# A change to a kernel

A Trainium2 kernel in raw Bass. Each change is traced through the code before it is run; then its result is given, and at the end why.

## The kernel

This version passes the check below. Lines that stand in the diff are not repeated here, as marked.

~~~python
from contextlib import ExitStack
import concourse.bass as bass
from concourse import mybir
F32 = mybir.dt.float32
F32R = mybir.dt.float32r
I32 = mybir.dt.int32
U32 = mybir.dt.uint32
ALU = mybir.AluOpType
ACT = mybir.ActivationFunctionType
P = 128
SUB = 128
UNIT = 2 * SUB
HOT = (0, 5, 9, 10, 11, 13, 17)
# ... lines 14 to 20 stand in the diff
ZP = NPAIR // ZCH
# ... lines 22 to 31 stand in the diff
    for a in range(NF):
        for b in range(a + 1, NF):
            at[a, b] = k
            k += 1
    return [at[min(ORDER[n], ORDER[m]), max(ORDER[n], ORDER[m])] for n in range(NF) for m in range(n + 1, NF)]
def pair_runs():
    runs, at = [], 0
    for n in range(NF - 1):
        m, left = n, NF - 1 - n
        while left:
            k = min(left, ZP - at % ZP)
            runs.append((n, m, at // ZP, at % ZP, k))
            at, m, left = at + k, m + k, left - k
    return runs
RUNS = pair_runs()
# ... lines 47 to 52 stand in the diff
    B, D = dense.shape
# ... lines 54 to 60 stand in the diff
    TP = tables[HOT[0]].shape[0] // NCH
    assert TP * NCH == tables[HOT[0]].shape[0] and D == P
    HC = NCH // 2
    PIECES = 2 * NHOT
    scratch = nc.dram_tensor("gram_scratch", [2, NF - 1, NF - 1, UNIT], F32, kind="Internal").ap()
    with ExitStack() as ctx:
        def sb(name, shape, dt=F32):
            return ctx.enter_context(nc.sbuf_tensor(name, shape, dt))
        def ps(name, shape, dt=F32):
            return ctx.enter_context(nc.psum_tensor(name, shape, dt))
        def sem(name):
            return ctx.enter_context(nc.semaphore(name))
# ... lines 73 to 95 stand in the diff
        ident_zero, ident_ready, rownum_ready = sem("ident_zero"), sem("ident_ready"), sem("rownum_ready")
        pad_ready = sem("pad_ready")
        w_loaded = sem("w_loaded")
        w1_merged = sem("w1_merged")
# ... lines 100 to 106 stand in the diff
        turned_ready, turned_taken = sem("turned_ready"), sem("turned_taken")
        onehot_ready, onehot_used = sem("onehot_ready"), sem("onehot_used")
        sum_ready, sum_taken = sem("sum_ready"), sem("sum_taken")
        quads_ready, quads_taken_v, quads_taken_s = sem("quads_ready"), sem("quads_taken_v"), sem("quads_taken_s")
        gram_stored = sem("gram_stored")
        z_loaded = [sem("z_loaded0"), sem("z_loaded1")]
        y_free = sem("y_free")
        def stage(t):
            per_buffer = SUB * SLOT // (NCH * D)
# ... lines 116 to 165 stand in the diff
                sp.dma_start(stage(t), tables[HOT[t]].rearrange("(p c) d -> p (c d)", c=NCH)).then_inc(staged[t], 16)
            sp.dma_start(w1[:, 0, :], W1[0:P, :]).then_inc(w_loaded, 16)
            sp.dma_start(w1_tail[:, :], W1[P + NPAIR:2 * P + NPAIR, :]).then_inc(w_loaded, 16)
            sp.dma_start(w1[0:ZP, 1:1 + ZCH, :], W1[P:P + NPAIR, :].rearrange("(c p) n -> p c n", p=ZP)
                         ).then_inc(w_loaded, 16)
            sp.dma_start(w2[:, :, :], W2.rearrange("(c p) n -> p c n", p=P)).then_inc(w_loaded, 16)
# ... lines 172 to 182 stand in the diff
            pool.wait_ge(ident_zero, 1)
            nc.gpsimd.affine_select(out=ident[:, :], in_=ident[:, :], compare_op=ALU.not_equal, fill=1.0, base=0,
# ... lines 185 to 301 stand in the diff
            nc.vector.memset(feats[:, 0:2, :, NF:SLOT], 0.0).then_inc(pad_ready, 1)
            for t in range(NHOT):
                dve.wait_ge(hi_ready, t + 1)
                nc.vector.tensor_tensor(hot_lo[0:TP, t, :, :].rearrange("p c d -> p (c d)"), stage(t),
                                        hot_hi[0:TP, t, :, :].rearrange("p c d -> p (c d)").bitcast(F32),
# ... lines 307 to 397 stand in the diff
    import concourse.bacc as bacc
    from concourse.bass_utils import run_bass_kernel_spmd as run
    nc = bacc.Bacc("TRN2", target_bir_lowering=False, num_devices=1)
    arrays = {}
    def given(name, a):
        a = np.ascontiguousarray(a)
        arrays[name] = a
        return nc.dram_tensor(name, a.shape, mybir.dt.from_np(a.dtype), kind="ExternalInput").ap()
    B = inputs["r_dense_features"].shape[0]
    dense = given("dense", inputs["r_dense_features"])
    ids = given("ids", inputs["ids"])
    ids_by_table = given("ids_by_table", np.asarray(inputs["ids"]).T[list(HOT)])
    tables = [given(f"table{t}", inputs[f"tbl_{t}"]) for t in range(NTAB)]
    W1 = np.asarray(inputs["W_top1"])
    order = list(range(P)) + pair_rows() + list(range(P + NPAIR, 2 * P + NPAIR))
    W1 = given("W1", W1[order])
    W2 = given("W2", inputs["W_top2"])
    b1, b2, W3 = (given(n, np.asarray(inputs[n]).reshape(-1, P).T) for n in ("b_top1", "b_top2", "W_top3"))
    out = nc.dram_tensor("out", [B, 1], F32, kind="ExternalOutput").ap()
    dlrm(nc, dense, ids, ids_by_table, tables, W1, b1, W2, b2, W3, out)
    return run(nc, [arrays], core_ids=[0]).results[0]["out"]
~~~

## The check

Each version is built for the chip and then run in the instruction-level simulator with its race detector on. The run must end, and the outputs must be finite and agree with the reference within bounds. A version can fail by a data race, a semaphore race, a deadlock, NaN or inf, wrong values, a read of memory that it has not written, or a refusal by the build. The simulator fills memory that was never written with NaN and refuses most reads of bytes that still belong to an earlier tile. The race detector takes semaphore waits and drains, with what follows from them, as order. Queue order serves between TensorE's matmuls and transposes, except in the row-tile case below; on another engine it does not order a compute instruction's write after an earlier compute instruction's read, whatever the distance. It also counts as data races, when nothing orders them, two engines on one PSUM bank and 32-partition quadrant, reads included; two matmuls from different row tiles of one tiling mode into one bank and quadrant; and two Pool instructions in which different Q7 cores both read or both write the same 16 partitions, the cores being counted from each operand's start partition. A wait on an engine's compute instruction covers its earlier compute instructions. Most reads of SBUF or PSUM bytes last written under another tensor's name are refused, padding included.

## Change 1, to the kernel above

~~~diff
--- before.py
+++ after.py
@@ -14,7 +14,7 @@
 NTAB = 26
 NF = NTAB + 1
 COLD = tuple(t for t in range(NTAB) if t not in HOT)
-ORDER = (0,) + tuple(1 + t for t in COLD) + tuple(1 + t for t in HOT)
+ORDER = tuple(1 + t for t in COLD) + (0,) + tuple(1 + t for t in HOT)
 NCOLD, NHOT = len(COLD), len(HOT)
 NPAIR = NF * (NF - 1) // 2
 ZCH = 3
@@ -22,10 +22,14 @@
 PB = 4
 BATCHES = [list(range(k, min(k + PB, NCOLD + 1))) for k in range(0, NCOLD + 1, PB)]
 NB = len(BATCHES)
+DENSE = NCOLD
+COLD_IN = [len([f for f in b if f != DENSE]) for b in BATCHES]
 SLOT = 32
 QUADS = SUB // 4
 GQ = 8
 GB = QUADS // GQ
+STEP = ("T0 G0 G1 L0 T1 G2 G3 T2 L1 L2 T3 G4 G5 T4 G6 G7 T5 L3 L4 T6 L5 D0 H0 T7 H1 H2 H3 "
+        "T8 L6 H4 H5 T9 H6").split()
 LOW = NF // 2
 def pair_rows():
     at, k = {}, P
@@ -47,6 +51,14 @@
 def reached(eng, semaphore, value):
     if not isinstance(value, int) or value > 0:
         eng.wait_ge(semaphore, value)
+def items(kinds):
+    return [(x[0], int(x[1:])) for x in STEP if x[0] in kinds]
+def sum_items(kinds):
+    n, out = 0, []
+    for kind, k in items(kinds):
+        out.append((kind, k, n))
+        n += kind in "LDH"
+    return out
 def settle(eng, passed):
     eng.sem_inc(passed, 1)
 def dlrm(nc, dense, ids, ids_by_table, tables, W1, b1, W2, b2, W3, out):
@@ -54,7 +66,9 @@
     H1, H2 = W2.shape
     O1, O2 = H1 // P, H2 // P
     NU = B // UNIT
-    GROUPS = O1 + O2 + 1
+    GROUPS = 1 + O1 + O2 + 1
+    assert items("T") == [("T", k) for k in range(2 * NB)] and items("G") == [("G", k) for k in range(2 * GB)]
+    assert items("L") == [("L", k) for k in range(NHOT)] and items("DH") == [("D", 0)] + [("H", k) for k in range(GROUPS - 1)]
     CH = {t: -(-tables[t].shape[0] // P) for t in HOT}
     assert len(set(CH.values())) == 1
     NCH = CH[HOT[0]]
@@ -73,23 +87,26 @@
         ident = sb("ident", [P, P])
         row_number = sb("row_number", [P, NCH])
         w1 = sb("w1", [P, 1 + ZCH, H1])
-        w1_tail = sb("w1_tail", [P, H1])
         w2 = sb("w2", [P, O1, H2])
         w3 = sb("w3", [P, O2])
         bias1 = sb("bias1", [P, O1])
         bias2 = sb("bias2", [P, O2])
         hot_hi = sb("hot_hi", [P, NHOT, NCH, D], F32R)
         hot_lo = sb("hot_lo", [P, NHOT, NCH, D], F32R)
-        ids_sb = sb("ids_sb", [P, 2, 2, NTAB], I32)
+        all_ids = sb("all_ids", [P, 2 * NU, NTAB], I32)
+        ids_now = sb("ids_now", [P, 2, NTAB], I32)
         rows = sb("rows", [P, 2, 1 + NCOLD, D])
         hot_ids = sb("hot_ids", [P, NHOT, UNIT], I32)
-        onehot = sb("onehot", [P, 2, HC, UNIT], F32R)
+        onehot = sb("onehot", [P, 2, 2, HC, UNIT], F32R)
         feats = sb("feats", [P, 4, SUB, SLOT])
         gram = sb("gram", [P, NF - 1, SUB])
         z = sb("z", [P, 2, ZCH, UNIT])
+        dense_rows = sb("dense_rows", [P, 2, D])
+        dense_t = sb("dense_t", [P, UNIT])
         h1 = sb("h1", [P, O1, UNIT])
         h2 = sb("h2", [P, O2, UNIT])
         y = sb("y", [1, UNIT])
+        w1_tail = h1[:, :, :].rearrange("p c n -> p (c n)")[:, 0:H1]
         turned = ps("turned", [P, 2, PB, P])
         sums = ps("sums", [P, 2, 2 * UNIT])
         quads = ps("quads", [P, 2, GQ, P])
@@ -100,7 +117,8 @@
         staged = [sem(f"staged{t}") for t in range(NHOT)]
         hi_ready, hot_ready = sem("hi_ready"), sem("hot_ready")
         sp_passed, pool_passed = sem("sp_passed"), sem("pool_passed")
-        ids_loaded = [sem("ids_loaded0"), sem("ids_loaded1")]
+        ids_loaded, ids_ready = sem("ids_loaded"), sem("ids_ready")
+        mlp_dense_loaded = sem("mlp_dense_loaded")
         dense_loaded = [sem(f"dense_loaded{a}") for a in range(2)]
         rows_loaded = [[sem(f"rows_loaded{a}_{k}") for k in range(NB)] for a in range(2)]
         hot_ids_loaded = sem("hot_ids_loaded")
@@ -116,50 +134,52 @@
             at = t % per_buffer * NCH * D
             return feats[0:TP, 2 + t // per_buffer, :, :].rearrange("p s f -> p (s f)")[:, at:at + NCH * D]
         def sums_before(u):
+            if isinstance(u, int) and u == 0:
+                return NHOT
             return 2 * NHOT + (NHOT + GROUPS) * (u - 1)
         def features(q, first, count):
             return feats[:, q, :, first:first + count].rearrange("p s f -> p f s")
         block = ctx.enter_context(nc.Block())
         @block.sync
         def _(sp):
-            def load_ids(u, par):
+            def load_hot_ids(u):
                 reached(sp, onehot_ready, PIECES * u)
                 settle(sp, sp_passed)
                 sp.dma_start(hot_ids[0:TP, :, :],
                              ids_by_table[0:NHOT, bass.ds(u * UNIT, UNIT)].unsqueeze(0).to_broadcast([TP, NHOT, UNIT])
                              ).then_inc(hot_ids_loaded, 16)
-                for k in range(NB):
-                    for a in range(2):
-                        reached(sp, rows_loaded[a][k], 16 * sum(f > 0 for f in BATCHES[k]) * (u - 1))
-                    settle(sp, sp_passed)
-                sp.dma_start(ids_sb[:, par, :, :],
-                             ids[bass.ds(u * UNIT, UNIT), :].rearrange("(a p) f -> p a f", p=P)
-                             ).then_inc(ids_loaded[par], 16)
             def load_dense(u, a):
-                reached(sp, turned_ready, 2 * NB * u - 2 * NB + a * NB + 1)
+                reached(sp, turned_ready, 2 * NB * u - 2 * NB + (a + 1) * NB)
                 settle(sp, sp_passed)
-                sp.dma_start(rows[:, a, 0, :], dense[bass.ds(u * UNIT + a * SUB, SUB), :]
+                sp.dma_start(rows[:, a, DENSE, :], dense[bass.ds(u * UNIT + a * SUB, SUB), :]
                              ).then_inc(dense_loaded[a], 16)
-            def step(u, par, j, more):
-                if more:
-                    load_ids(u + 1, 1 - par)
-                if not isinstance(u, int) or u > 0:
+            def load_mlp_dense(u, sums_made):
+                sp.wait_ge(sum_ready, sums_made)
+                settle(sp, sp_passed)
+                sp.dma_start(dense_rows[:, :, :], dense[bass.ds(u * UNIT, UNIT), :].rearrange("(a p) d -> p a d", p=P)
+                             ).then_inc(mlp_dense_loaded, 16)
+            def step(u, par, first=False, last=False):
+                if not first:
+                    load_mlp_dense(u - 1, sums_before(u))
+                if not last:
+                    load_hot_ids(u + 1)
+                if not first:
                     sp.wait_ge(sum_ready, sums_before(u))
-                    settle(sp, sp_passed)
                 for a in range(2):
-                    if more:
-                        load_dense(u + 1, a)
-                    reached(sp, quads_taken_v, 2 * GB * u + (a + 1) * GB)
-                    reached(sp, quads_taken_s, 2 * GB * u + (a + 1) * GB)
+                    sp.wait_ge(quads_taken_v, 2 * GB * u + (a + 1) * GB)
+                    sp.wait_ge(quads_taken_s, 2 * GB * u + (a + 1) * GB)
                     settle(sp, sp_passed)
                     for n0, n1 in ((0, LOW), (LOW, NF - 1)):
                         sp.dma_start(scratch[par, n0:n1, n0:, a * SUB:(a + 1) * SUB], gram[n0:n1, n0:, :]
                                      ).then_inc(gram_stored, 16)
+                    if not last:
+                        load_dense(u + 1, a)
                 sp.wait_ge(gram_stored, 64 * u + 64)
                 settle(sp, sp_passed)
-                for n, m, c, p, k in RUNS:
+                for n, m, c, p, k in RUNS[::2] if last else RUNS:
                     sp.dma_start(z[p:p + k, par, c, :], scratch[par, n, m:m + k, :]).then_inc(z_loaded[par], 16)
-            load_ids(0, 0)
+            sp.dma_start(all_ids[:, :, :], ids.rearrange("(t p) f -> p t f", p=P)).then_inc(ids_loaded, 16)
+            load_hot_ids(0)
             load_dense(0, 0)
             load_dense(0, 1)
             for t in range(NHOT):
@@ -172,11 +192,12 @@
             sp.dma_start(w3[:, :], W3).then_inc(w_loaded, 16)
             sp.dma_start(bias1[:, :], b1).then_inc(w_loaded, 16)
             sp.dma_start(bias2[:, :], b2).then_inc(w_loaded, 16)
-            step(0, 0, 0, True)
+            step(0, 0, first=True)
             with sp.Fori(0, (NU - 2) // 2) as i:
-                step(2 * i + 1, 1, i, True)
-                step(2 * i + 2, 0, i + 1, True)
-            step(NU - 1, 1, NU // 2 - 1, False)
+                step(2 * i + 1, 1)
+                step(2 * i + 2, 0)
+            step(NU - 1, 1, last=True)
+            load_mlp_dense(NU - 1, sums_before(NU - 1) + 1)
         @block.gpsimd
         def _(pool):
             nc.gpsimd.memset(ident[:, :], 0.0).then_inc(ident_zero, 1)
@@ -185,117 +206,130 @@
                                     pattern=[[-1, P]], channel_multiplier=1).then_inc(ident_ready, 1)
             nc.gpsimd.iota(row_number[:, :], pattern=[[1, NCH]], base=0, channel_multiplier=NCH,
                            allow_small_or_imprecise_dtypes=True).then_inc(rownum_ready, 1)
-            def step(u, par, j):
-                reached(pool, ids_loaded[par], 16 * j + 16)
-                settle(pool, pool_passed)
+            def step(u):
                 for a in range(2):
+                    for k in range(NB):
+                        reached(pool, rows_loaded[a][k], 16 * COLD_IN[k] * u)
+                    nc.gpsimd.tensor_copy(ids_now[:, a, :], all_ids[:, bass.ds(2 * u + a, 1), :].squeeze(1)
+                                          ).then_inc(ids_ready, 1)
+                    pool.wait_ge(ids_ready, 2 * u + a + 1)
+                    settle(pool, pool_passed)
                     for k, batch in enumerate(BATCHES):
                         reached(pool, turned_ready, 2 * NB * u - 2 * NB + a * NB + k + 1)
                         settle(pool, pool_passed)
                         for f in batch:
-                            if f == 0:
+                            if f == DENSE:
                                 continue
-                            t = COLD[f - 1]
+                            t = COLD[f]
                             nc.gpsimd.indirect_dma_start(
                                 out=rows[:, a, f, :], out_offset=None, in_=tables[t],
-                                in_offset=bass.IndirectOffsetOnAxis(ap=ids_sb[:, par, a, t:t + 1].bitcast(U32), axis=0),
+                                in_offset=bass.IndirectOffsetOnAxis(ap=ids_now[:, a, t:t + 1].bitcast(U32), axis=0),
                             ).then_inc(rows_loaded[a][k], 16)
-            step(0, 0, 0)
-            with pool.Fori(0, (NU - 2) // 2) as i:
+            pool.wait_ge(ids_loaded, 16)
+            step(0)
+            with pool.Fori(1, NU) as u:
+                step(u)
+        @block.tensor
+        def _(pe):
+            def transposes(u, k):
+                a, b = k // NB, k % NB
+                if DENSE in BATCHES[b]:
+                    pe.wait_ge(dense_loaded[a], 16 * u + 16)
+                pe.wait_ge(rows_loaded[a][b], 16 * COLD_IN[b] * (u + 1))
+                reached(pe, turned_taken, 2 * NB * u + k - 1)
+                for n, f in enumerate(BATCHES[b]):
+                    last = nc.tensor.transpose(turned[:, k % 2, n, :], rows[:, a, f, :], ident[:, :])
+                last.then_inc(turned_ready, 1)
+            def lookup(u, par, t, n, bank):
+                reached(pe, sum_taken, n - 1)
+                for c2 in range(2):
+                    pe.wait_ge(onehot_ready, PIECES * u + 2 * t + c2 + 1)
+                    for c in range(HC):
+                        chunk = c2 * HC + c
+                        pick = onehot[0:TP, (NHOT * par + t) % 2, c2, c, :]
+                        nc.tensor.matmul(sums[:, bank, 0:UNIT], hot_hi[0:TP, t, chunk, :], pick,
+                                         start=(chunk == 0), stop=False)
+                        last = nc.tensor.matmul(sums[:, bank, 0:UNIT], hot_lo[0:TP, t, chunk, :], pick,
+                                                start=False, stop=(chunk == NCH - 1))
+                    last.then_inc(sum_ready if c2 else onehot_used, 1)
+            def products(u, par, b):
+                q = 2 * par + b // GB
+                if b == 0:
+                    pe.wait_ge(sum_taken, sums_before(u))
+                    pe.wait_ge(turned_taken, 2 * NB * (u + 1))
+                reached(pe, quads_taken_v, 2 * GB * u + b - 1)
+                reached(pe, quads_taken_s, 2 * GB * u + b - 1)
+                for g in range(GQ):
+                    s = 4 * (b % GB * GQ + g)
+                    four = feats[:, q, s:s + 4, :]
+                    last = nc.tensor.matmul(quads[:, b % 2, g, 0:4 * (NF - 1)], four.rearrange("p s f -> p (s f)"),
+                                            four[:, :, 1:NF], start=True, stop=True)
+                last.then_inc(quads_ready, 1)
+            def dense_transposes(u, n, bank):
+                pe.wait_ge(mlp_dense_loaded, 16 * u + 16)
+                pe.wait_ge(sum_taken, n - 1)
+                for a in range(2):
+                    last = nc.tensor.transpose(sums[:, bank, a * SUB:(a + 1) * SUB], dense_rows[:, a, :], ident[:, :])
+                last.then_inc(sum_ready, 1)
+            def layer_sum(u, par, j, h, n, bank):
+                if h == 0:
+                    pe.wait_ge(z_loaded[par], 16 * len(RUNS) * (j + 1))
+                if h < O1:
+                    cols = slice(h * P, (h + 1) * P)
+                    terms = [(w1[0:ZP, 1 + c, cols], z[0:ZP, par, c, :]) for c in range(ZCH)]
+                    terms.append((w1[:, 0, cols], dense_t[:, :]))
+                elif h < O1 + O2:
+                    terms = [(w2[:, c, (h - O1) * P:(h - O1 + 1) * P], h1[:, c, :]) for c in range(O1)]
+                else:
+                    terms = [(w3[:, c:c + 1], h2[:, c, :]) for c in range(O2)]
+                pe.wait_ge(sum_taken, n if h in (0, O1, O1 + O2) else n - 1)
+                for k, (lhs, rhs) in enumerate(terms):
+                    last = nc.tensor.matmul(sums[0:lhs.shape[1], bank, 0:UNIT], lhs, rhs,
+                                            start=(k == 0), stop=(k == len(terms) - 1))
+                last.then_inc(sum_ready, 1)
+            def step(u, par, j, kinds="TLGDH"):
+                for kind, k, n in sum_items(kinds):
+                    bank = (sums_before(u if isinstance(u, int) else 2 + par) + n) % 2
+                    if kind == "T":
+                        transposes(u + 1, k)
+                    elif kind == "L":
+                        lookup(u + 1, 1 - par, k, sums_before(u) + n, bank)
+                    elif kind == "G":
+                        products(u, par, k)
+                    elif kind == "D":
+                        dense_transposes(u - 1, sums_before(u) + n, bank)
+                    else:
+                        layer_sum(u - 1, 1 - par, j - 1 + par, k, sums_before(u) + n, bank)
+            pe.wait_ge(rownum_ready, 1)
+            pe.wait_ge(ident_ready, 1)
+            for t in range(NHOT):
+                pe.wait_ge(hot_ready, t + 1)
+                lookup(0, 0, t, t, t % 2)
+            for k in range(2 * NB):
+                transposes(0, k)
+            pe.wait_ge(pad_ready, 2)
+            step(0, 0, 0, "TLG")
+            pe.wait_ge(w_loaded, 16 * 7)
+            pe.wait_ge(w1_merged, 1)
+            with pe.Fori(0, (NU - 2) // 2) as i:
                 step(2 * i + 1, 1, i)
                 step(2 * i + 2, 0, i + 1)
-            step(NU - 1, 1, NU // 2 - 1)
-        @block.tensor
-        def _(pe):
-            def transposes(u, par, a):
-                for k, batch in enumerate(BATCHES):
-                    if k == 0:
-                        pe.wait_ge(dense_loaded[a], 16 * u + 16)
-                    pe.wait_ge(rows_loaded[a][k], 16 * sum(f > 0 for f in batch) * (u + 1))
-                    reached(pe, turned_taken, 2 * NB * u + a * NB + k - 1)
-                    for n, f in enumerate(batch):
-                        last = nc.tensor.transpose(turned[:, (a * NB + k) % 2, n, :], rows[:, a, f, :], ident[:, :])
-                    last.then_inc(turned_ready, 1)
-            def lookups(u, n, bank):
-                for t in range(NHOT):
-                    reached(pe, sum_taken, n + t - 1)
-                    for c2 in range(2):
-                        pe.wait_ge(onehot_ready, PIECES * u + 2 * t + c2 + 1)
-                        for c in range(HC):
-                            chunk = c2 * HC + c
-                            nc.tensor.matmul(sums[:, (bank + t) % 2, 0:UNIT], hot_hi[0:TP, t, chunk, :],
-                                             onehot[0:TP, c2, c, :], start=(chunk == 0), stop=False)
-                            last = nc.tensor.matmul(sums[:, (bank + t) % 2, 0:UNIT], hot_lo[0:TP, t, chunk, :],
-                                                    onehot[0:TP, c2, c, :], start=False, stop=(chunk == NCH - 1))
-                        last.then_inc(sum_ready if c2 else onehot_used, 1)
-            def products(u, par, a):
-                q = 2 * par + a
-                pe.wait_ge(sum_taken, NHOT if isinstance(u, int) and u == 0 else sums_before(u))
-                pe.wait_ge(turned_taken, 2 * NB * u + (a + 1) * NB)
-                for b in range(GB):
-                    reached(pe, quads_taken_v, 2 * GB * u + a * GB + b - 1)
-                    reached(pe, quads_taken_s, 2 * GB * u + a * GB + b - 1)
-                    for g in range(GQ):
-                        four = feats[:, q, 4 * (b * GQ + g):4 * (b * GQ + g + 1), :]
-                        last = nc.tensor.matmul(quads[:, b % 2, g, 0:4 * (NF - 1)], four.rearrange("p s f -> p (s f)"),
-                                                four[:, :, 1:NF], start=True, stop=True)
-                    last.then_inc(quads_ready, 1)
-            def layers(u, par, j, n, bank):
-                def group(g, terms):
-                    pe.wait_ge(sum_taken, n + g - 1)
-                    for k, (lhs, rhs) in enumerate(terms):
-                        last = nc.tensor.matmul(sums[0:lhs.shape[1], (bank + g) % 2, 0:UNIT], lhs, rhs,
-                                                start=(k == 0), stop=(k == len(terms) - 1))
-                    last.then_inc(sum_ready, 1)
-                dense_t = feats[:, 2 * par:2 * par + 2, :, 0]
-                pe.wait_ge(z_loaded[par], 16 * len(RUNS) * (j + 1))
-                for o in range(O1):
-                    cols = slice(o * P, (o + 1) * P)
-                    group(o, [(w1[:, 0, cols], dense_t)]
-                          + [(w1[0:ZP, 1 + c, cols], z[0:ZP, par, c, :]) for c in range(ZCH)])
-                pe.wait_ge(sum_taken, n + O1)
-                for o in range(O2):
-                    group(O1 + o, [(w2[:, c, o * P:(o + 1) * P], h1[:, c, :]) for c in range(O1)])
-                pe.wait_ge(sum_taken, n + O1 + O2)
-                group(O1 + O2, [(w3[:, c:c + 1], h2[:, c, :]) for c in range(O2)])
-            pe.wait_ge(rownum_ready, 1)
-            pe.wait_ge(ident_ready, 1)
-            pe.wait_ge(hot_ready, NHOT)
-            lookups(0, 0, 0)
-            transposes(0, 0, 0)
-            lookups(1, NHOT, NHOT)
-            pe.wait_ge(pad_ready, 2)
-            products(0, 0, 0)
-            transposes(0, 0, 1)
-            products(0, 0, 1)
-            pe.wait_ge(w_loaded, 16 * 7)
-            pe.wait_ge(w1_merged, 1)
-            def step(u, par, j, more):
-                n, bank = sums_before(u), sums_before(par) % 2
-                transposes(u, par, 0)
-                if more:
-                    lookups(u + 1, n, bank)
-                    n, bank = n + NHOT, bank + NHOT
-                products(u, par, 0)
-                transposes(u, par, 1)
-                layers(u - 1, 1 - par, j - 1 + par, n, bank)
-                products(u, par, 1)
-            with pe.Fori(0, (NU - 2) // 2) as i:
-                step(2 * i + 1, 1, i, True)
-                step(2 * i + 2, 0, i + 1, True)
-            step(NU - 1, 1, NU // 2 - 1, False)
-            n = sums_before(NU - 1) + GROUPS
-            layers(NU - 1, 1, NU // 2 - 1, n, n)
-        def take_quads(eng, copy, taken, samples, u, a):
-            for b in range(GB):
-                eng.wait_ge(quads_ready, 2 * GB * u + a * GB + b + 1)
-                if b == 0:
-                    reached(eng, gram_stored, 64 * u + 32 * a)
-                for s in samples:
-                    block_s = quads[32 * s:32 * s + NF - 1, b % 2, :, s * (NF - 1):(s + 1) * (NF - 1)]
-                    at = 4 * b * GQ + s
-                    last = copy(gram[0:NF - 1, :, at:at + 4 * GQ - s:4], block_s.rearrange("p g m -> p m g"))
-                last.then_inc(taken, 1)
+            step(NU - 1, 1, NU // 2 - 1, "GDH")
+            for kind, k, n in sum_items("DH"):
+                n += sums_before(NU - 1) + GROUPS
+                if kind == "D":
+                    dense_transposes(NU - 1, n, n % 2)
+                else:
+                    layer_sum(NU - 1, 1, NU // 2 - 1, k, n, n % 2)
+        def take_quads(eng, copy, taken, samples, u, b):
+            eng.wait_ge(quads_ready, 2 * GB * u + b + 1)
+            if b % GB == 0:
+                reached(eng, gram_stored, 64 * u + 32 * (b // GB))
+            for s in samples:
+                block_s = quads[32 * s:32 * s + NF - 1, b % 2, :, s * (NF - 1):(s + 1) * (NF - 1)]
+                at = 4 * (b % GB) * GQ + s
+                last = copy(gram[0:NF - 1, :, at:at + 4 * GQ - s:4], block_s.rearrange("p g m -> p m g"))
+            last.then_inc(taken, 1)
         @block.vector
         def _(dve):
             nc.vector.memset(y[0:1, :], 0.0).then_inc(y_free, 16)
@@ -307,91 +341,113 @@
                                         ALU.subtract).then_inc(hot_ready, 1)
             dve.wait_ge(hot_ready, NHOT)
             nc.vector.memset(feats[:, 2:4, :, NF:SLOT], 0.0).then_inc(pad_ready, 1)
-            def make_onehots(u, n):
-                dve.wait_ge(hot_ids_loaded, 16 * u + 16)
-                for t in range(NHOT):
-                    for c2 in range(2):
-                        if c2 == 0:
-                            reached(dve, onehot_used, NHOT * u + t)
-                        else:
-                            reached(dve, sum_ready, n + t)
-                        for c in range(HC):
-                            chunk = c2 * HC + c
-                            last = nc.vector.tensor_scalar(onehot[0:TP, c2, c, :], hot_ids[0:TP, t, :],
-                                                           row_number[0:TP, chunk:chunk + 1], None, ALU.is_equal)
-                        last.then_inc(onehot_ready, 1)
-            def step(u, more):
-                if more:
-                    make_onehots(u + 1, NHOT if isinstance(u, int) and u == 0 else sums_before(u))
-                for a in range(2):
-                    take_quads(dve, nc.vector.tensor_copy, quads_taken_v, (0, 1), u, a)
+            def make_onehot(u, par, t):
+                if t == 0:
+                    dve.wait_ge(hot_ids_loaded, 16 * u + 16)
+                for c2 in range(2):
+                    reached(dve, onehot_used, NHOT * u + t - 1 + c2)
+                    for c in range(HC):
+                        chunk = c2 * HC + c
+                        last = nc.vector.tensor_scalar(onehot[0:TP, (NHOT * par + t) % 2, c2, c, :],
+                                                       hot_ids[0:TP, t, :], row_number[0:TP, chunk:chunk + 1], None,
+                                                       ALU.is_equal)
+                    last.then_inc(onehot_ready, 1)
+            def ahead():
+                order = []
+                for kind, k in items("LG"):
+                    at = len(order)
+                    if kind == "L":
+                        gs = [n for n, x in enumerate(order) if x[0] == "G"]
+                        at = gs[-1] if gs else 0
+                        while at < len(order) and order[at][0] == "L":
+                            at += 1
+                        ls = [n for n, x in enumerate(order) if x[0] == "L"]
+                        at = max(at, ls[-1] + 1 if ls else 0)
+                    order.insert(at, (kind, k))
+                return order
+            def step(u, par, kinds="LG"):
+                for kind, k in ahead():
+                    if kind == "L" and kind in kinds:
+                        make_onehot(u + 1, 1 - par, k)
+                    elif kind == "G":
+                        take_quads(dve, nc.vector.tensor_copy, quads_taken_v, (0, 1), u, k)
             dve.wait_ge(rownum_ready, 1)
-            make_onehots(0, 0)
-            step(0, True)
+            for t in range(NHOT):
+                make_onehot(0, 0, t)
             dve.wait_ge(w_loaded, 16 * 7)
-            nc.vector.tensor_tensor(w1[:, 0, :], w1[:, 0, :], w1_tail[:, :], ALU.add).then_inc(w1_merged, 1)
+            nc.vector.tensor_tensor(w1[:, 0, :], w1[:, 0, :], w1_tail, ALU.add).then_inc(w1_merged, 1)
+            step(0, 0)
             with dve.Fori(0, (NU - 2) // 2) as i:
-                step(2 * i + 1, True)
-                step(2 * i + 2, True)
-            step(NU - 1, False)
+                step(2 * i + 1, 1)
+                step(2 * i + 2, 0)
+            step(NU - 1, 1, "G")
         @block.scalar
         def _(act):
-            def take_turned(u, par, a):
-                for k, batch in enumerate(BATCHES):
-                    act.wait_ge(turned_ready, 2 * NB * u + a * NB + k + 1)
-                    nc.scalar.activation(features(2 * par + a, batch[0], len(batch)),
-                                         turned[:, (a * NB + k) % 2, 0:len(batch), :], ACT.Copy
-                                         ).then_inc(turned_taken, 1)
-            def take_lookups(u, par, n, bank):
-                for t in range(NHOT):
-                    act.wait_ge(sum_ready, n + t + 1)
-                    nc.scalar.activation(feats[:, 2 * par:2 * par + 2, :, 1 + NCOLD + t],
-                                         sums[:, (bank + t) % 2, 0:UNIT].rearrange("p (a s) -> p a s", a=2), ACT.Copy
-                                         ).then_inc(sum_taken, 1)
-            def take_layers(u, n, bank):
-                def group(g, out_ap, m, func, **more):
-                    act.wait_ge(sum_ready, n + g + 1)
-                    nc.scalar.activation(out_ap, sums[0:m, (bank + g) % 2, 0:UNIT], func, **more
-                                         ).then_inc(sum_taken, 1)
-                for o in range(O1):
-                    group(o, h1[:, o, :], P, ACT.Relu, bias=bias1[:, o:o + 1])
-                for o in range(O2):
-                    group(O1 + o, h2[:, o, :], P, ACT.Relu, bias=bias2[:, o:o + 1])
-                act.wait_ge(y_free, 16 * u + 16)
-                group(O1 + O2, y[0:1, :], 1, ACT.Copy)
-                act.wait_ge(sum_taken, n + GROUPS)
-                act.dma_start(out[bass.ds(u * UNIT, UNIT), :].rearrange("n o -> o n"), y[0:1, :]
-                              ).then_inc(y_free, 16)
-            def take_products(u, a):
-                take_quads(act, lambda o, i: nc.scalar.activation(o, i, ACT.Copy), quads_taken_s, (2, 3), u, a)
+            def take_turned(u, par, k):
+                a, batch = k // NB, BATCHES[k % NB]
+                act.wait_ge(turned_ready, 2 * NB * u + k + 1)
+                nc.scalar.activation(features(2 * par + a, batch[0], len(batch)), turned[:, k % 2, 0:len(batch), :],
+                                     ACT.Copy).then_inc(turned_taken, 1)
+            def take_lookup(par, t, n, bank):
+                act.wait_ge(sum_ready, n + 1)
+                nc.scalar.activation(feats[:, 2 * par:2 * par + 2, :, 1 + NCOLD + t],
+                                     sums[:, bank, 0:UNIT].rearrange("p (a s) -> p a s", a=2), ACT.Copy
+                                     ).then_inc(sum_taken, 1)
+            def take_dense(n, bank):
+                act.wait_ge(sum_ready, n + 1)
+                nc.scalar.activation(dense_t[:, :], sums[:, bank, 0:UNIT], ACT.Copy).then_inc(sum_taken, 1)
+            def take_layer(u, h, n, bank):
+                act.wait_ge(sum_ready, n + 1)
+                if h < O1:
+                    o, bias = h1[:, h, :], bias1[:, h:h + 1]
+                elif h < O1 + O2:
+                    o, bias = h2[:, h - O1, :], bias2[:, h - O1:h - O1 + 1]
+                else:
+                    act.wait_ge(y_free, 16 * u + 16)
+                    nc.scalar.activation(y[0:1, :], sums[0:1, bank, 0:UNIT], ACT.Copy).then_inc(sum_taken, 1)
+                    act.wait_ge(sum_taken, n + 1)
+                    act.dma_start(out[bass.ds(u * UNIT, UNIT), :].rearrange("n o -> o n"), y[0:1, :]
+                                  ).then_inc(y_free, 16)
+                    return
+                nc.scalar.activation(o, sums[:, bank, 0:UNIT], ACT.Relu, bias=bias).then_inc(sum_taken, 1)
+            def step(u, par, kinds="TLGDH"):
+                for kind, k, n in sum_items(kinds):
+                    bank = (sums_before(u if isinstance(u, int) else 2 + par) + n) % 2
+                    if kind == "T":
+                        take_turned(u + 1, 1 - par, k)
+                    elif kind == "L":
+                        take_lookup(1 - par, k, sums_before(u) + n, bank)
+                    elif kind == "G":
+                        take_quads(act, lambda o, i: nc.scalar.activation(o, i, ACT.Copy), quads_taken_s, (2, 3), u, k)
+                    elif kind == "D":
+                        take_dense(sums_before(u) + n, bank)
+                    else:
+                        take_layer(u - 1, k, sums_before(u) + n, bank)
             for t in range(NHOT):
                 act.wait_ge(staged[t], 16)
                 nc.scalar.activation(hot_hi[0:TP, t, :, :].rearrange("p c d -> p (c d)"), stage(t), ACT.Copy
                                      ).then_inc(hi_ready, 1)
-            take_lookups(0, 0, 0, 0)
-            take_turned(0, 0, 0)
+            for t in range(NHOT):
+                take_lookup(0, t, t, t % 2)
+            for k in range(2 * NB):
+                take_turned(0, 0, k)
             act.wait_ge(hot_ready, NHOT)
-            take_lookups(1, 1, NHOT, NHOT)
-            take_products(0, 0)
-            take_turned(0, 0, 1)
-            take_products(0, 1)
+            step(0, 0, "TLG")
             act.wait_ge(w_loaded, 16 * 7)
-            def step(u, par, more):
-                n, bank = sums_before(u), sums_before(par) % 2
-                take_turned(u, par, 0)
-                if more:
-                    take_lookups(u + 1, 1 - par, n, bank)
-                    n, bank = n + NHOT, bank + NHOT
-                take_products(u, 0)
-                take_turned(u, par, 1)
-                take_layers(u - 1, n, bank)
-                take_products(u, 1)
+            act.wait_ge(w1_merged, 1)
             with act.Fori(0, (NU - 2) // 2) as i:
-                step(2 * i + 1, 1, True)
-                step(2 * i + 2, 0, True)
-            step(NU - 1, 1, False)
-            n = sums_before(NU - 1) + GROUPS
-            take_layers(NU - 1, n, n)
+                step(2 * i + 1, 1)
+                step(2 * i + 2, 0)
+            step(NU - 1, 1, "GDH")
+            act.wait_ge(gram_stored, 64 * NU)
+            for n, m, c, p, k in RUNS[1::2]:
+                act.dma_start(z[p:p + k, 1, c, :], scratch[1, n, m:m + k, :]).then_inc(z_loaded[1], 16)
+            for kind, k, n in sum_items("DH"):
+                n += sums_before(NU - 1) + GROUPS
+                if kind == "D":
+                    take_dense(n, n % 2)
+                else:
+                    take_layer(NU - 1, k, n, n % 2)
             act.wait_ge(y_free, 16 * NU + 16)
 def kernel(**inputs):
     import numpy as np
~~~

### Trace

1. Hunks in order, with 26 tables, 7 hot, so NCOLD=19, NHOT=7, NB=5.
 - ORDER puts dense at position 19. DENSE, COLD_IN=[4,4,4,4,3] and STEP are new.
 - `items` and `sum_items` are new, and GROUPS gains one.
 - Buffers: all_ids, ids_now, dense_rows and dense_t are added, onehot is doubled, and w1_tail becomes a view of h1.
 - Semaphores: ids_loaded becomes single; ids_ready and mlp_dense_loaded are new.
 - SP: dense is loaded twice, load_hot_ids is split off, and the last z loads are halved.
 - Pool: ids are copied per half.
 - PE, DVE and ACT: everything is re-sequenced by STEP. DVE uses `ahead()`. ACT issues the other half of the last z loads.

2. Asserts. STEP holds T0..T9 (2*NB=10), G0..G7 (2*GB=8), L0..L6, D0 and H0..H6. GROUPS-1 = O1+O2+1 must be 7, so O1+O2=6. The shapes are in the inputs; 4 and 2 fit, and are used below.

3. Order. Position f<19 is COLD[f], 19 is dense, and 20+t is HOT[t]. Pool uses `t = COLD[f]`, skips DENSE, and ACT writes slot `1 + NCOLD + t` = 20+t. `pair_rows` maps by min and max of ORDER, and a dot product is symmetric. The weight rows therefore follow the new order.

4. Sum numbering. Prologue lookups are 0..6, and sums_before(0)=7. Step 0 makes 7 more, giving 14 = sums_before(1). Each middle step makes 7+1+7=15, so the next values are 29 and 44. Bank for par 1 uses sums_before(3)=44, even like 14; par 0 uses 29, odd. The last step makes 8, and the tail starts at sums_before(NU-1)+GROUPS. PE and ACT share one list. Sum n waits `sum_taken >= n-1`, which frees sum n-2 of that bank.

5. Onehot slots. Global lookup g=7u+t uses slot g%2, equal to (7*par+t)%2. Can DVE overwrite a half still in use? For c2=0 it waits onehot_used >= g-1, so lookup g-2's first half is done. For c2=1 it waits >= g, so lookup g-1's first half is done. The tensor page says matmuls complete in program order, so g-2's second half is done too. The trip u=0, t=1, c2=1 waits 1, which PE reaches from pieces already made. Closed.

6. Does the DVE order deadlock? Running `ahead()` by hand gives G0 L0 G1 G2 L1 L2 G3 G4 G5 G6 L3 L4 L5 L6 G7.
 - L2's second half needs PE's L1 first half. PE has L1 and L2 after T2 and before G4, and neither needs DVE's G3.
 - PE G5 wants quads_taken_v 8u+4, which DVE's G3 supplies.
 - L6 before G7 needs PE's L5 first half. PE order is G7 T5 L3 L4 T6 L5, and PE's G7 needs only 8u+6, already given by G0..G5.
 - T5 and T6 need gathered rows only. Only T9 needs dense for a=1, whose load follows DVE's G7.
 - T4 needs dense a=0, loaded after G3. SP waits 8u+4 from both takers, and PE passed G3 earlier.
 No cycle is found.

7. hot_ids. SP loads u+1 after onehot_ready 14(u+1), all pieces of u. Before that it waits sum_ready >= sums_before(u), made wholly in step u-1 (step 1 waits 14). DVE's L0 of step u waits for this load, and nothing it awaits is behind L0.

8. Pool. For u=0 the waits are not positive; a=1, k=4 gives -10+5+5=0. Before rewriting ids_now[:, a], it waits all rows_loaded[a][k] at 16*COLD_IN*u, so the old gathers have finished reading the indices. `ids_ready >= 2u+a+1` covers the copy before the gather. all_ids index 2u+a is row block u*256+a*128. Rows are reused only after turned_ready for the same batch. Pool reads and writes SBUF only, on the same partitions.

9. Dense rows. load_dense(u+1,a) waits 10u+5(a+1), the transpose of batch 4, which holds slot 19. The value was for batch 0 before; it moved with the slot.
 For the MLP copy, load u-1 waits all sums of step u-1, including the preceding dense transpose. The tail load waits sums_before(NU-1)+1, where D0 is sum 0 of that step. PE waits 16u+16. dense_t is written by ACT after D's sum_ready, which follows earlier layer matmuls on PE; H0 waits sum_taken >= n, covering D. Two fp32 transposes share a sums bank at disjoint columns, and the PSUM page says clearing the bits leaves data.

10. Layers. H4 and H6 wait sum_taken >= n, so all h1 and h2 writes are done. H5 comes after H4. z chunks come first with start, dense_t last; K of 117 and 128 start at partition 0. H0's j: u=1 gives 0, u=2 gives j-1+par=0, u=3 gives 1. These match loads of z[0], z[1], z[0].

11. w1_tail on h1. The view has O1*256 columns, and H1=O1*128 fit. The name is h1's, so no foreign bytes are read. DVE waits w_loaded 112 (seven DMAs) and merges; ACT waits w1_merged before its first h1 write. DVE now waits for weights before step 0, but SP issues them without waits. Both merge inputs start at partition 0.

12. feats. ACT writes buffer 1-par in step u after T or L of step u on PE, later than step u-1's products. G0 of u waits turned_taken 10(u+1) and sums_before(u), so every slot is filled; pad_ready 2 covers padding. For step 0, ACT waits hot_ready 7 before writing over the staging area.

13. gram and scratch. The b=4 takers wait 64u+32; the a=1 stores need quads_taken 8u+8, so they cannot fill that count. The quads pair b%2 is freed by both takers at b-1, and DVE and ACT read different quadrants.

14. Last z loads. SP issues RUNS[::2], ACT RUNS[1::2]; together they give the full 16*len(RUNS). Are ACT's writes ordered after PE's reads of z[1] for NU-3? ACT waits gram_stored 64*NU. Those stores were issued by SP after `sum_ready >= sums_before(NU-1)`, which includes those layers. The full count also covers the scratch writes. ACT has no `settle`, yet its out DMA likewise follows a bare wait, and the wait itself is the order.

15. Space. Per partition, with NCH=8, O1=4, O2=2:
 - ident 512, row_number 32, w1 8192, w2 4096, w3 and biases 32: 12864
 - hot_hi and hot_lo 57344: 70208
 - ids_now 208, rows 20480, hot_ids 7168: 98064
 - onehot 16384, feats 65536: 179984
 - gram 13312, z 6144: 199440
 - dense buffers 2048, h1 4096, h2 2048, y 1024: 208656
 all_ids adds 208*NU, against about 208 KiB usable by the SBUF page, so NU up to about 19 fits. B is not printed. PSUM is 2+2+4=8 banks, unchanged.

16. Weighing. No fault was found in counts, slots or order. The riskiest new access is the doubled onehot second half, closed by `reached(dve, onehot_used, NHOT * u + t - 1 + c2)` with in-order matmul completion. What remains open is the space, which depends on B, and the ACT DMAs without a settle. The forecast is a pass.

Verdict before the run: it passes the check (chance of passing: 83 in 100).

### Result

The version passed the check.

## Why change 1 passed

A near version deadlocked:

~~~text
DeadlockException: Deadlock detected!
simulate(): machine quiescent with 12 timeline(s) still parked — deadlock:
  The program has branches, so an instruction said to be still to come may never run.
  Core 0: PE is stuck at I-2153 (EventSemaphore, just before kernel.py:271): mlp_dense_loaded (Sem119) is 112 and must be >= 128. Everything found on this core that adds to it has run; SP I-325 (DMACopy, kernel.py:159) is the last in program order.
  Core 0: DVE is stuck at I-3239 (EventSemaphore, just after kernel.py:330): barrier_Pool_Activation_PE_DVE_SP_release (Sem97) is 0 and must be >= 1. PL I-3244 (EventSemaphore) would add 4, but comes 1 instruction after I-3243, where PL is stuck.
[cut]
~~~

From that version to this one:

~~~diff
--- before.py
+++ after.py
@@ -154,6 +154,6 @@
                 sp.dma_start(rows[:, a, DENSE, :], dense[bass.ds(u * UNIT + a * SUB, SUB), :]
                              ).then_inc(dense_loaded[a], 16)
-            def load_mlp_dense(u):
-                sp.wait_ge(sum_ready, sums_before(u + 1))
+            def load_mlp_dense(u, sums_made):
+                sp.wait_ge(sum_ready, sums_made)
                 settle(sp, sp_passed)
                 sp.dma_start(dense_rows[:, :, :], dense[bass.ds(u * UNIT, UNIT), :].rearrange("(a p) d -> p a d", p=P)
@@ -161,5 +161,5 @@
             def step(u, par, first=False, last=False):
                 if not first:
-                    load_mlp_dense(u - 1)
+                    load_mlp_dense(u - 1, sums_before(u))
                 if not last:
                     load_hot_ids(u + 1)
@@ -198,4 +198,5 @@
                 step(2 * i + 2, 0)
             step(NU - 1, 1, last=True)
+            load_mlp_dense(NU - 1, sums_before(NU - 1) + 1)
         @block.gpsimd
         def _(pool):
~~~

The easiest place to break was the dense operand of the last unit's layers. Each `load_mlp_dense(u - 1, ...)` is issued one step late, at the start of `step(u)`, so the steps load units 0 to NU-2 only. PE's tail still runs `dense_transposes(NU - 1, n, n % 2)`, which waits `mlp_dense_loaded` at 16*NU.

The near version lacks the SP call after the last step. Its message fits: the semaphore is 112 (seven loads), PE needs 128, and everything found that adds to it has run. That puts NU at 8, an inference from `16 * u + 16`. DVE's barrier line is a consequence.

Here `load_mlp_dense(NU - 1, sums_before(NU - 1) + 1)` supplies the eighth load. Its wait is 104+1=105. The last step's D0 is the first sum after 104, so unit 6's transposes have finished reading `dense_rows` before it is overwritten. Merely adding a call to the old helper would have waited for sums_before(8)=119. Only 104+8=112 sums exist before PE's tail D0, so that too would deadlock (not run). The new `sums_made` argument avoids this.

The deciding rule comes from the code, and the message confirms it: every waited count needs an increment that can run before it.

On a chip. No chip run of this version is shown, and a pass in the simulator leaves that open.

The trace in hindsight. The forecast was right. Step 9 decided it: it pairs the tail load's wait, "sums_before(NU-1)+1", with D0 as sum 0 of the last step and with PE's 16u+16.

Step 6 has one false sentence: "T5 and T6 need gathered rows only". They also wait `turned_taken`, at 10(u+1)+4 and 10(u+1)+5. ACT supplies these in PE's own order, so no cycle arises.

Step 2 and step 15 rest on assumed shapes (O1=4, O2=2, NCH=8). With NU=8 from the message, `all_ids` is 1664 bytes, and step 15's total becomes 210320 of about 212,800. The pass settles for this check both open doubts, the space and ACT's DMAs without a settle.

To carry over. When a load is moved to run one step behind its unit, count the increments against the consumer's last wait. Check also that the load issued after the loop waits only for work that comes before its consumer.
